# A change to a kernel

A Trainium2 kernel in Tile for eight cores. Each change is traced through the code before it is run; then its result is given, and at the end why.

## The inputs

From the reference program:

~~~python
kernel_name = 'mk_seq_postln_d1_jaxref_r8_d2a7df'
_drawn_inputs = setup_float32
def setup_float32(seed: int=0):
    np.random.seed(seed)
    _w = jnp.asarray
    def _L0_attn_setup():
        import jax, jax.numpy as jnp
        import numpy as np
        B, N, DIM = (2, 256, 128)
        H = 16
        HD = DIM // H
        key = jax.random.key(0)
        ks = jax.random.split(key, 4)
        x = jax.random.normal(ks[0], (B, N, DIM), dtype=jnp.float32)
        w_qkv = jax.random.normal(ks[1], (DIM, 3 * DIM), dtype=jnp.float32) / np.sqrt(DIM)
        w_proj = jax.random.normal(ks[2], (DIM, DIM), dtype=jnp.float32) / np.sqrt(DIM)
        b_proj = jax.random.normal(ks[3], (DIM,), dtype=jnp.float32) * 0.01
        return {'x': x, 'w_qkv': w_qkv, 'w_proj': w_proj, 'b_proj': b_proj}
    _L0_attn_in = _L0_attn_setup()
    def _L0_ffn_setup():
        import jax, jax.numpy as jnp
        import numpy as np
        D_MODEL = 128
        H_SHARED = 256
        H_ROUTED = 128
        N_EXPERTS = 8
        TOP_K = 2
        key = jax.random.key(0)
        ks = jax.random.split(key, 8)
        B, T = (2, 256)
        sc_d = 1.0 / np.sqrt(D_MODEL)
        sc_hs = 1.0 / np.sqrt(H_SHARED)
        sc_hr = 1.0 / np.sqrt(H_ROUTED)
        return {'x': jax.random.normal(ks[0], (B, T, D_MODEL), dtype=jnp.float32), 'router_w': jax.random.normal(ks[1], (N_EXPERTS, D_MODEL), dtype=jnp.float32) * sc_d, 'router_bias': jnp.zeros((N_EXPERTS,), dtype=jnp.float32), 'sw1': jax.random.normal(ks[2], (D_MODEL, H_SHARED), dtype=jnp.float32) * sc_d, 'sw3': jax.random.normal(ks[3], (D_MODEL, H_SHARED), dtype=jnp.float32) * sc_d, 'sw2': jax.random.normal(ks[4], (H_SHARED, D_MODEL), dtype=jnp.float32) * sc_hs, 'ew1': jax.random.normal(ks[5], (N_EXPERTS, D_MODEL, H_ROUTED), dtype=jnp.float32) * sc_d, 'ew2': jax.random.normal(ks[6], (N_EXPERTS, H_ROUTED, D_MODEL), dtype=jnp.float32) * sc_hr}
    _L0_ffn_in = _L0_ffn_setup()
    _d = {'L0_attn_x': _L0_attn_in['x'], 'L0_attn_w_qkv': _L0_attn_in['w_qkv'], 'L0_attn_w_proj': _L0_attn_in['w_proj'], 'L0_attn_b_proj': _L0_attn_in['b_proj'], 'L0_ffn_router_w': _L0_ffn_in['router_w'], 'L0_ffn_router_bias': _L0_ffn_in['router_bias'], 'L0_ffn_sw1': _L0_ffn_in['sw1'], 'L0_ffn_sw3': _L0_ffn_in['sw3'], 'L0_ffn_sw2': _L0_ffn_in['sw2'], 'L0_ffn_ew1': _L0_ffn_in['ew1'], 'L0_ffn_ew2': _L0_ffn_in['ew2']}
    _x0 = _d['L0_attn_x']
    _d['L0_attn_x'] = jax.random.normal(jax.random.fold_in(jax.random.key(0), 1), (8, 1024, 128), dtype=_x0.dtype)
    del _x0
    return _d
def setup_float32(seed=0):
    import zlib
    import numpy as np
    out = dict(_drawn_inputs(seed))
    spreads = {'L0_ffn_router_bias': (0.0, 0.1)}
    factors = {}
    for name, (base, spread) in spreads.items():
        noise = np.random.default_rng([zlib.crc32(name.encode()), seed]).standard_normal(out[name].shape)
        drawn = base * np.exp(spread * noise) if base else spread * noise
        out[name] = jnp.asarray(drawn.astype(out[name].dtype))
    for name, factor in factors.items():
        out[name] = (out[name] * factor).astype(out[name].dtype)
    return out
def setup_inputs():
    return {k: jnp.asarray(v).astype(jnp.bfloat16) for k, v in setup_float32(0).items()}
~~~

## The kernel

This version passes the check below.

~~~python
import concourse.tile as tile
from concourse import bass, mybir
from concourse.masks import make_identity
from concourse.kernels.custom_comms.mesh import tile_mesh_allgather_device
BF = mybir.dt.bfloat16
F32 = mybir.dt.float32
I32 = mybir.dt.int32
I16 = mybir.dt.int16
ACTF = mybir.ActivationFunctionType
OP = mybir.AluOpType
ET = mybir.EngineType
NT = 1024
H = 16
HD = 8
D = 128
E = 8
LOG2E = 1.4426950408889634
LN2 = 0.6931471805599453
QS = (HD ** -0.5) * LOG2E * 128.0
ESC = LN2 / 128.0
PA = 0.33203125
PB = 0.66796875
BLOCKS = [(0, 4), (4, 2), (6, 2)]
NDVE = [[2, 8, 8, 8], [2, 2, 2, 2], [2, 2, 2, 0]]
def input_shard_spec():
    return {"L0_attn_x": (("core_a", "core_b", "hbm"), None, None)}
def kernel(tc, ins, outs):
    nc = tc.nc
    out = outs[0]
    x = ins["L0_attn_x"]
    with (
        tc.sbuf_pool(name="const", bufs=1) as cp,
        tc.sbuf_pool(name="pp", bufs=8) as pp,
        tc.sbuf_pool(name="dp", bufs=4) as dp,
        tc.sbuf_pool(name="work", bufs=2) as wp,
        tc.psum_pool(name="psa", bufs=2) as psa,
        tc.psum_pool(name="psd", bufs=1) as psd,
        tc.psum_pool(name="pav", bufs=1) as pav,
        tc.psum_pool(name="pm", bufs=2) as pm,
        tc.tile_pool(name="dr", bufs=2, space=bass.MemoryType.DRAM) as dr,
        tc.manual_schedule(engines={ET.PE, ET.Activation}),
    ):
        X = cp.tile([128, 8, D], BF, name="X")
        xr = x[0].rearrange("(p t) c -> p t c", t=8)
        W = cp.tile([128, 384], BF, name="W")
        nc.sync.dma_start(out=X[:, 0:4, :], in_=xr[:, 0:4, :])
        nc.scalar.dma_start(out=W[:], in_=ins["L0_attn_w_qkv"][:, :])
        nc.sync.dma_start(out=X[:, 4:8, :], in_=xr[:, 4:8, :])
        rw8 = cp.tile([8, 128], BF, name="rw8")
        nc.sync.dma_start(out=rw8[:], in_=ins["L0_ffn_router_w"][:, :])
        rbias = cp.tile([128, 8], BF, name="rbias")
        nc.sync.dma_start(out=rbias[:], in_=ins["L0_ffn_router_bias"][:].unsqueeze(0).to_broadcast([128, 8]))
        bproj = cp.tile([1, D], BF, name="bproj")
        nc.sync.dma_start(out=bproj[:], in_=ins["L0_attn_b_proj"][:].unsqueeze(0))
        Wp = cp.tile([128, D], BF, name="Wp")
        nc.sync.dma_start(out=Wp[:], in_=ins["L0_attn_w_proj"][:, :])
        sw1 = cp.tile([128, 256], BF, name="sw1")
        nc.sync.dma_start(out=sw1[:], in_=ins["L0_ffn_sw1"][:, :])
        sw3 = cp.tile([128, 256], BF, name="sw3")
        nc.sync.dma_start(out=sw3[:], in_=ins["L0_ffn_sw3"][:, :])
        sw2 = cp.tile([128, 2, D], BF, name="sw2")
        nc.sync.dma_start(out=sw2[:], in_=ins["L0_ffn_sw2"].rearrange("(k p) d -> p k d", p=128))
        ew1 = cp.tile([128, E, 128], BF, name="ew1")
        nc.sync.dma_start(out=ew1[:], in_=ins["L0_ffn_ew1"].rearrange("e d h -> d e h"))
        ew2 = cp.tile([128, E, D], BF, name="ew2")
        nc.sync.dma_start(out=ew2[:], in_=ins["L0_ffn_ew2"].rearrange("e h d -> h e d"))
        ident = cp.tile([128, 128], BF, name="ident")
        make_identity(nc, ident[:])
        Wpad = cp.tile([128, 2, H, 32], BF, name="Wpad")
        nc.vector.memset(Wpad[:], 0.0)
        identf = cp.tile([128, 128], F32, name="identf")
        make_identity(nc, identf[:])
        ones1 = cp.tile([1, 128], BF, name="ones1")
        nc.vector.memset(ones1[:], 1.0)
        magic = cp.tile([128, 4], I32, name="magic")
        nc.vector.memset(magic[:], 0x5F3759DF)
        Va = cp.tile([128, 8, H, 32], BF, name="Va")
        nc.gpsimd.memset(Va[:], 1.0)
        VA = cp.tile([128, 8, H, 32], BF, name="VA")
        VB = cp.tile([128, 8, H, 32], BF, name="VB")
        nc.gpsimd.memset(VA[:], PA)
        nc.gpsimd.memset(VB[:], PB)
        xT = cp.tile([128, 8, 128], BF, name="xT")
        xTf = xT[:].rearrange("c t p -> c (t p)")
        QT = cp.tile([128, 4, NT], BF, name="QT")
        KT = cp.tile([128, 4, NT], BF, name="KT")
        def xpose(hf, eng):
            xps = pm.tile([128, 4, 128], BF, name="xps", tag="m")
            for t in range(4):
                nc.tensor.transpose(xps[:, t, :], X[:, hf * 4 + t, :], ident[:])
            if eng == "a":
                nc.scalar.copy(xT[:, hf * 4:hf * 4 + 4, :], xps[:])
            else:
                nc.vector.tensor_copy(out=xT[:, hf * 4:hf * 4 + 4, :], in_=xps[:])
        def emit_qk(g, qk, half, eng, pool=pm, tag="m"):
            p = pool.tile([128, 512], F32, name="qkps", tag=tag)
            lhs = Wpad[:, qk, 4 * g:4 * g + 4, :].rearrange("c j d -> c (j d)")
            nc.tensor.matmul(p[:], lhsT=lhs, rhs=xTf[:, half * 512:half * 512 + 512], start=True, stop=True)
            o = (QT if qk == 0 else KT)[:, g, half * 512:half * 512 + 512]
            sc = QS if qk == 0 else 1.0
            if eng == "a":
                nc.scalar.activation(out=o, in_=p[:], func=ACTF.Copy, scale=sc)
            elif qk == 0:
                nc.vector.tensor_scalar(out=o, in0=p[:], scalar1=sc, scalar2=None, op0=OP.mult)
            else:
                nc.vector.tensor_copy(out=o, in_=p[:])
        def emit_v(hf):
            vps = pm.tile([128, 4, 128], F32, name="vps", tag="m")
            for t in range(4):
                nc.tensor.matmul(vps[:, t, :], lhsT=xT[:, hf * 4 + t, :], rhs=W[:, 256:384], start=True, stop=True)
            k = slice(hf * 4, hf * 4 + 4)
            nc.vector.tensor_copy(out=Va[:, k, :, 0:8], in_=vps[:].rearrange("p t (h d) -> p t h d", h=H))
            nc.gpsimd.tensor_scalar(out=VA[:, k, :, 0:8], in0=Va[:, k, :, 0:8], scalar1=PA, scalar2=1.0, op0=OP.mult, op1=OP.mult)
            nc.gpsimd.tensor_scalar(out=VB[:, k, :, 0:8], in0=Va[:, k, :, 0:8], scalar1=PB, scalar2=1.0, op0=OP.mult, op1=OP.mult)
        O = cp.tile([128, 8, H, HD], BF, name="O")
        def rsqrt(dst, var, n):
            a = wp.tile([128, n], F32, name="rs_a")
            nc.vector.tensor_scalar(out=a[:], in0=var, scalar1=1e-5, scalar2=None, op0=OP.add)
            b = wp.tile([128, n], I32, name="rs_b")
            nc.vector.tensor_scalar(out=b[:], in0=a[:].bitcast(I32), scalar1=1, scalar2=None, op0=OP.logical_shift_right)
            nc.vector.tensor_tensor(out=dst.bitcast(I32), in0=magic[:, 0:n], in1=b[:], op=OP.subtract)
            for _ in range(2):
                c = wp.tile([128, n], F32, name="rs_c")
                nc.vector.tensor_tensor(out=c[:], in0=dst, in1=dst, op=OP.mult)
                nc.vector.scalar_tensor_tensor(out=c[:], in0=c[:], scalar=-0.5, in1=a[:], op0=OP.mult, op1=OP.mult)
                nc.vector.scalar_tensor_tensor(out=dst, in0=c[:], scalar=1.5, in1=dst, op0=OP.add, op1=OP.mult)
        def layernorm(dst, y, n):
            st = wp.tile([128, n, 6], F32, name="ln_st")
            mv = wp.tile([128, n, 2], F32, name="ln_mv")
            rs = wp.tile([128, n], F32, name="ln_rs")
            for t in range(n):
                nc.vector.bn_stats(out=st[:, t, :], in_=y[:, t, :])
            for t in range(n):
                nc.vector.bn_aggr(out=mv[:, t, :], in_=st[:, t, :])
            rsqrt(rs[:], mv[:, :, 1], n)
            for t in range(n):
                nc.vector.tensor_scalar(
                    out=dst[:, t, :], in0=y[:, t, :], scalar1=mv[:, t, 0:1], scalar2=rs[:, t:t + 1],
                    op0=OP.subtract, op1=OP.mult,
                )
        def ffn(t0, T, mode):
            N = T * 128
            ds = lambda i: bass.ts(i, 128)
            sx = str(T)
            def bank(shape, dt, name):
                return pm.tile(shape, dt, name=name, tag="m")
            atp = bank([128, T, 128], BF, "atp")
            for t in range(T):
                nc.tensor.transpose(atp[:, t, :], O[:, t0 + t, :, :].rearrange("p h d -> p (h d)"), ident[:])
            aT = wp.tile([128, T, 128], BF, name="aT" + sx)
            nc.vector.tensor_copy(out=aT[:], in_=atp[:])
            yield 2
            yp = bank([128, T, D], F32, "yp")
            for t in range(T):
                nc.tensor.matmul(yp[:, t, :], lhsT=ident[:], rhs=X[:, t0 + t, :], start=True, stop=False)
                nc.tensor.matmul(yp[:, t, :], lhsT=ones1[:], rhs=bproj[:], start=False, stop=False)
                nc.tensor.matmul(yp[:, t, :], lhsT=aT[:, t, :], rhs=Wp[:], start=False, stop=True)
            y1 = wp.tile([128, T, D], F32, name="y1" + sx, bufs=1)
            layernorm(y1, yp, T)
            yield 5
            ytp = bank([128, T, 128], F32, "ytp")
            for t in range(T):
                nc.tensor.transpose(ytp[:, t, :], y1[:, t, :], identf[:])
            yT = wp.tile([128, N], BF, name="yT" + sx, bufs=1)
            yTf = wp.tile([128, T, 128], F32, name="yTf" + sx, bufs=1)
            if mode == "tail":
                nc.scalar.copy(yT[:], ytp[:].rearrange("d t p -> d (t p)"))
                nc.vector.tensor_copy(out=yTf[:], in_=ytp[:])
            else:
                nc.vector.tensor_copy(out=yTf[:], in_=ytp[:])
                nc.gpsimd.tensor_copy(out=yT[:], in_=yTf[:].rearrange("d t p -> d (t p)"))
            yield 3
            rp = bank([128, T, E], F32, "rp")
            for t in range(T):
                nc.tensor.matmul(rp[:, t, :], lhsT=yTf[:, t, :], rhs=rwT[:], start=True, stop=True)
            yield 1
            th = wp.tile([128, T, E], F32, name="th" + sx)
            nc.scalar.activation(out=th[:], in_=rp[:], func=ACTF.Tanh, scale=0.5)
            s = wp.tile([128, T, E], F32, name="s" + sx)
            nc.vector.tensor_scalar(out=s[:], in0=th[:], scalar1=0.5, scalar2=0.5, op0=OP.mult, op1=OP.add)
            sel = wp.tile([128, T, E], F32, name="sel" + sx)
            nc.vector.tensor_tensor(out=sel[:], in0=s[:], in1=rbf[:].unsqueeze(1).to_broadcast([128, T, E]), op=OP.add)
            top = wp.tile([128, T, 8], F32, name="top" + sx)
            for t in range(T):
                nc.vector.max(out=top[:, t, :], in_=sel[:, t, :])
            nc.vector.memset(top[:, :, 2:8], -3.0e38)
            rep = wp.tile([128, T, E], F32, name="rep" + sx)
            for t in range(T):
                nc.vector.match_replace(out=rep[:, t, :], in_to_replace=top[:, t, :], in_values=sel[:, t, :], imm_value=-3.3e38)
            mask = wp.tile([128, T, E], F32, name="mask" + sx)
            nc.vector.tensor_tensor(out=mask[:], in0=rep[:], in1=sel[:], op=OP.not_equal)
            gs = wp.tile([128, T, E], F32, name="gs" + sx)
            nc.vector.tensor_tensor(out=gs[:], in0=mask[:], in1=s[:], op=OP.mult)
            den = wp.tile([128, T], F32, name="den" + sx)
            nc.vector.tensor_reduce(out=den[:], in_=gs[:], axis=mybir.AxisListType.X, op=OP.add)
            ok = wp.tile([128, T], F32, name="ok" + sx)
            nc.vector.tensor_scalar(out=ok[:], in0=den[:], scalar1=1e-9, scalar2=None, op0=OP.is_gt)
            de = wp.tile([128, T], F32, name="de" + sx)
            nc.vector.tensor_scalar(out=de[:], in0=den[:], scalar1=1e-9, scalar2=None, op0=OP.add)
            rc = wp.tile([128, T], F32, name="rc" + sx)
            nc.vector.reciprocal(out=rc[:], in_=de[:])
            nc.vector.tensor_tensor(out=rc[:], in0=rc[:], in1=ok[:], op=OP.mult)
            hh = wp.tile([128, T], F32, name="hh" + sx)
            nc.vector.tensor_scalar(out=hh[:], in0=ok[:], scalar1=-0.5, scalar2=0.5, op0=OP.mult, op1=OP.add)
            c1 = wp.tile([128, T, E], F32, name="c1" + sx)
            nc.vector.tensor_tensor(out=c1[:], in0=gs[:], in1=rc[:].unsqueeze(2).to_broadcast([128, T, E]), op=OP.mult)
            c2 = wp.tile([128, T, E], F32, name="c2" + sx)
            nc.vector.tensor_tensor(out=c2[:], in0=mask[:], in1=hh[:].unsqueeze(2).to_broadcast([128, T, E]), op=OP.mult)
            comb = wp.tile([128, T, E], BF, name="comb" + sx)
            nc.vector.tensor_tensor(out=comb[:], in0=c1[:], in1=c2[:], op=OP.add)
            SH = wp.tile([128, 2, N], BF, name="SH" + sx, bufs=1)
            def shared(k):
                ap_ = bank([128, N], F32, "ap_")
                nc.tensor.matmul(ap_[:], lhsT=sw1[:, k * 128:k * 128 + 128], rhs=yT[:], start=True, stop=True)
                bp = bank([128, N], F32, "bp")
                nc.tensor.matmul(bp[:], lhsT=sw3[:, k * 128:k * 128 + 128], rhs=yT[:], start=True, stop=True)
                yield 1
                ta = wp.tile([128, N], F32, name="ta" + sx, bufs=1)
                nc.scalar.activation(out=ta[:], in_=ap_[:], func=ACTF.Tanh, scale=0.5)
                u = wp.tile([128, N], F32, name="u" + sx, bufs=1)
                nc.vector.scalar_tensor_tensor(out=u[:], in0=ta[:], scalar=1.0, in1=ap_[:], op0=OP.add, op1=OP.mult)
                nc.vector.scalar_tensor_tensor(out=SH[:, k, :], in0=u[:], scalar=0.5, in1=bp[:], op0=OP.mult, op1=OP.mult)
                yield 3
            G = wp.tile([128, E, N], BF, name="G" + sx, bufs=1)
            GC = wp.tile([128, E, N], BF, name="GC" + sx, bufs=1)
            per = 1024 // N
            def gelu_mm(e0):
                hp = psa.tile([128, per, N], F32, name="hp" + sx, tag="s")
                for i in range(per):
                    nc.tensor.matmul(hp[:, i, :], lhsT=ew1[:, e0 + i, :], rhs=yT[:], start=True, stop=True)
                return hp
            def gelu_act(e0, hp):
                nc.scalar.activation(out=G[:, e0:e0 + per, :], in_=hp[:], func=ACTF.Gelu)
            def gelus():
                for e0 in range(0, E, per):
                    gelu_act(e0, gelu_mm(e0))
            if mode == "tail":
                yield 0
                gelus()
            for k in range(2):
                yield from shared(k)
            if mode == "tail":
                for e in range(E):
                    cb = bank([128, T, 128], F32, "cb")
                    for t in range(T):
                        nc.tensor.matmul(cb[:, t, :], lhsT=comb[:, t, e:e + 1].to_broadcast([128, 128]), rhs=ident[:], start=True, stop=True)
                    nc.vector.tensor_tensor(out=GC[:, e, :], in0=G[:, e, :], in1=cb[:].rearrange("m t p -> m (t p)"), op=OP.mult)
            else:
                ctp = bank([T * E, 128], BF, "ctp")
                nc.tensor.transpose(ctp[:], comb[:].rearrange("p t e -> p (t e)"), ident[:])
                cts = wp.tile([T * E, 128], BF, name="cts" + sx)
                nc.vector.tensor_copy(out=cts[:], in_=ctp[:])
                cbd = dr.tile([T * E, 128], BF, name="cbd" + sx)
                nc.sync.dma_start(out=cbd[:], in_=cts[:])
                cbs = wp.tile([128, T, E, 128], BF, name="cbs" + sx, bufs=1)
                nc.sync.dma_start(out=cbs[:].rearrange("q t e p -> q (t e) p"), in_=cbd[:].unsqueeze(0).to_broadcast([128, T * E, 128]))
                if mode == "late":
                    yield "late"
                else:
                    yield 6
                if mode == "late":
                    gelus()
                else:
                    for e0 in range(0, E, per):
                        inject.append((lambda e0=e0: gelu_mm(e0), lambda hp, e0=e0: gelu_act(e0, hp)))
                    yield 6
                for e in range(E):
                    eng = nc.gpsimd if e % 3 == 2 else nc.vector
                    eng.tensor_tensor(out=GC[:, e, :].rearrange("h (t p) -> h t p", t=T), in0=G[:, e, :].rearrange("h (t p) -> h t p", t=T), in1=cbs[:, :, e, :], op=OP.mult)
                yield 6
            op_ = bank([128, T, D], F32, "op_")
            for t in range(T):
                nc.tensor.matmul(op_[:, t, :], lhsT=yT[:, ds(t)], rhs=ident[:], start=True, stop=False)
                for k in range(2):
                    nc.tensor.matmul(op_[:, t, :], lhsT=SH[:, k, ds(t)], rhs=sw2[:, k, :], start=False, stop=False)
                for e in range(E):
                    nc.tensor.matmul(op_[:, t, :], lhsT=GC[:, e, ds(t)], rhs=ew2[:, e, :], start=False, stop=(e == E - 1))
            zo = wp.tile([128, T, D], BF, name="zo" + sx)
            layernorm(zo, op_, T)
            ev = wp.tile([128, 8, T * D], BF, name="ev" + sx, bufs=1)
            tile_mesh_allgather_device(
                tc, ev[:], zo[:].rearrange("p t c -> p (t c)"), "R p f -> S p R f", replica_groups=[list(range(8))])
            nc.sync.dma_start(
                out=out.rearrange("r (p t) c -> p r t c", t=8)[:, :, t0:t0 + T, :],
                in_=ev[:].rearrange("p r (t c) -> p r t c", t=T))
            yield 0
        steps = []
        for b, (t0, T) in enumerate(BLOCKS):
            r = 4 // T
            for g in range(4):
                slots = [(b, g, kg, j) for kg in range(8 // r) for j in range(4)]
                nd = NDVE[b][g]
                lim = len(slots) - 4
                dv = set()
                for i in range(nd):
                    dv.add(int((i + 0.5) * lim / nd))
                acts = [s for i, s in enumerate(slots) if i not in dv]
                dves = [(i, s) for i, s in enumerate(slots) if i in dv]
                assert len(acts) % 2 == 0
                for i in range(0, len(acts), 2):
                    pos = slots.index(acts[i + 1])
                    dd = []
                    while dves and dves[0][0] <= pos:
                        dd.append(dves.pop(0)[1])
                    steps.append(dict(b=b, g=g, acts=acts[i:i + 2], dves=dd, last=(i + 2 >= len(acts))))
                assert not dves
        NS = len(steps)
        S = {}
        def score(dst, slot):
            b, g, kg, j = slot
            t0, T = BLOCKS[b]
            r, w = 4 // T, T * 128
            R = slice(32 * j, 32 * j + 32)
            for kk in range(r):
                kt = kg * r + kk
                nc.tensor.matmul(
                    dst[:, kk * w:kk * w + w], lhsT=KT[R, g, kt * 128:kt * 128 + 128],
                    rhs=QT[R, g, t0 * 128:t0 * 128 + w], start=True, stop=True)
        def scores(i):
            t = psa.tile([128, 2, 512], F32, name="sc", tag="s")
            for u, slot in enumerate(steps[i]["acts"]):
                score(t[:, u, :], slot)
            S[i] = t
            SD[i] = []
            for slot in steps[i]["dves"]:
                td = psd.tile([128, 512], F32, name="sd", tag="d")
                score(td[:], slot)
                SD[i].append(td)
        SD = {}
        avt = {}
        cnt = {}
        def av(slot, rhs_list):
            b, g, kg, j = slot
            t0, T = BLOCKS[b]
            r, w = 4 // T, T * 128
            if (b, g) not in avt:
                avt[(b, g)] = pav.tile([128, 512], F32, name="avt", tag="av")
            A = avt[(b, g)]
            h = 4 * g + j
            for kk in range(r):
                kt = kg * r + kk
                c = cnt.get((b, g, j), 0)
                cnt[(b, g, j)] = c + 1
                for n, (V, P) in enumerate(rhs_list):
                    nc.tensor.matmul(
                        A[32 * j:32 * j + 32, 0:w], lhsT=V[:, kt, h, :], rhs=P[:, kk * w:kk * w + w],
                        start=(c == 0 and n == 0), stop=(c == 7 and n == len(rhs_list) - 1),
                        tile_position=(0, 32 * j))
        def finish_group(b, g):
            t0, T = BLOCKS[b]
            w = T * 128
            A = avt.pop((b, g))
            As = wp.tile([128, 512], BF, name="As")
            nc.vector.tensor_copy(out=As[:, 0:w], in_=A[:, 0:w])
            return As
        def finish_group2(b, g, As):
            t0, T = BLOCKS[b]
            tp = pm.tile([128, T, 4, 32], BF, name="tp", tag="m")
            for t in range(T):
                nc.tensor.transpose(tp[:, t, :, :].rearrange("p j d -> p (j d)"), As[:, t * 128:t * 128 + 128], ident[:])
            rec = wp.tile([128, T, 4, 1], F32, name="rec" + str(T))
            nc.vector.reciprocal(out=rec[:], in_=tp[:, :, :, 8:9])
            nc.vector.tensor_tensor(
                out=O[:, t0:t0 + T, 4 * g:4 * g + 4, :], in0=tp[:, :, :, 0:8],
                in1=rec[:].to_broadcast([128, T, 4, 8]), op=OP.mult)
        inject = []
        inflight = []
        nxt = [0]
        def prefetch():
            if inject:
                mm, act = inject.pop(0)
                inflight.append((None, act, mm()))
            elif nxt[0] < NS:
                scores(nxt[0])
                inflight.append((nxt[0], None, None))
                nxt[0] += 1
        xpose(0, "v")
        nc.vector.tensor_copy(
            out=Wpad[:, :, :, 0:8],
            in_=W[:, 0:256].rearrange("c (q h d) -> c q h d", q=2, h=H),
        )
        emit_qk(0, 0, 0, "v", psd, "d")
        emit_qk(0, 1, 0, "a", pav, "av")
        prefetch()
        prefetch()
        xpose(1, "v")
        emit_v(0)
        emit_qk(0, 1, 1, "v")
        pend = [lambda: emit_v(1)]
        for g in range(1, 4):
            for a in ((0, 0), (1, 0), (1, 1)):
                pend.append(lambda g=g, a=a: emit_qk(g, a[0], a[1], "v"))
        for g in range(4):
            pend.append(lambda g=g: emit_qk(g, 0, 1, "v"))
        rwT = cp.tile([128, 8], F32, name="rwT")
        rbf = cp.tile([128, 8], F32, name="rbf")
        def misc_setup():
            rwp = pm.tile([128, 8], BF, name="rwp", tag="m")
            nc.tensor.transpose(rwp[:], rw8[:], ident[0:8, 0:8])
            nc.vector.tensor_copy(out=rwT[:], in_=rwp[:])
            nc.vector.tensor_copy(out=rbf[:], in_=rbias[:])
        pend.append(misc_setup)
        avq = []
        gens = []
        wait = 0
        fin = []
        for i in range(NS):
            st = steps[i]
            while inflight[0][0] is None:
                _, act, hp = inflight.pop(0)
                act(hp)
                prefetch()
            inflight.pop(0)
            P = pp.tile([128, 2, 512], BF, name="P")
            nc.scalar.activation(out=P[:], in_=S.pop(i)[:], func=ACTF.Exp, scale=ESC)
            for u, slot in enumerate(st["acts"]):
                avq.append((i + 1, slot, [(Va, P[:, u, :])]))
            for slot, td in zip(st["dves"], SD.pop(i)):
                ib = dp.tile([128, 512], I16, name="ib")
                nc.vector.tensor_scalar(out=ib[:], in0=td[:], scalar1=16256.0, scalar2=0.0, op0=OP.add, op1=OP.max)
                mb = dp.tile([128, 512], I16, name="mb")
                nc.vector.tensor_scalar(out=mb[:], in0=ib[:], scalar1=0x7F, scalar2=0x3F80, op0=OP.bitwise_and, op1=OP.bitwise_or)
                eb = dp.tile([128, 512], I16, name="eb")
                nc.vector.tensor_scalar(out=eb[:], in0=ib[:], scalar1=0x7F80, scalar2=None, op0=OP.bitwise_and)
                em = dp.tile([128, 512], BF, name="em")
                nc.vector.tensor_tensor(out=em[:], in0=ib[:].bitcast(BF), in1=mb[:].bitcast(BF), op=OP.mult)
                avq.append((i + 4, slot, [(VA, em), (VB, eb[:].bitcast(BF))]))
            prefetch()
            if pend:
                pend.pop(0)()
            if st["last"] or i % 2 == 1:
                flush = st["last"]
                rest = []
                for item in avq:
                    if flush or item[0] <= i + 1:
                        av(item[1], item[2])
                    else:
                        rest.append(item)
                avq[:] = rest
            if st["last"]:
                fin.append((i + 2, st["b"], st["g"], finish_group(st["b"], st["g"])))
            while fin and (fin[0][0] <= i or i == NS - 1):
                _, b, g, As = fin.pop(0)
                finish_group2(b, g, As)
                if g == 3 and b < 2:
                    gens.append([i + 3, ffn(BLOCKS[b][0], BLOCKS[b][1], "mid" if b == 0 else "late")])
            if gens and gens[0][0] != "late" and gens[0][0] <= i:
                n = next(gens[0][1], None)
                if n is None:
                    gens.pop(0)
                else:
                    gens[0][0] = n if n == "late" else i + n
        for _, gen in gens:
            for _ in gen:
                pass
        for _ in ffn(BLOCKS[2][0], BLOCKS[2][1], "tail"):
            pass
~~~

## The check

Each version is built for the chip and then run in the instruction-level simulator with its race detector on. The run must end, and the outputs must be finite and agree with the reference within bounds. A version can fail by a data race, a semaphore race, a deadlock, NaN or inf, wrong values, a read of memory that it has not written, or a refusal by the build. The simulator fills memory that was never written with NaN and refuses most reads of bytes that still belong to an earlier tile. Tile gives a tile its slot at its first write; tiles of one tag take their slots in the order in which the code first writes them, while other ready work may be reordered; a deadlock over slots is found when the kernel is built.

## Change 1, to the kernel above

~~~diff
--- before.py
+++ after.py
@@ -21,7 +21,7 @@
 PA = 0.33203125
 PB = 0.66796875
 BLOCKS = [(0, 4), (4, 2), (6, 2)]
-NDVE = [[2, 8, 8, 8], [2, 2, 2, 2], [2, 2, 2, 0]]
+NDVE = [[4, 6, 6, 6], [2, 2, 2, 2], [2, 2, 2, 0]]
 def input_shard_spec():
     return {"L0_attn_x": (("core_a", "core_b", "hbm"), None, None)}
 def kernel(tc, ins, outs):
@@ -31,12 +31,12 @@
     with (
         tc.sbuf_pool(name="const", bufs=1) as cp,
         tc.sbuf_pool(name="pp", bufs=8) as pp,
-        tc.sbuf_pool(name="dp", bufs=4) as dp,
+        tc.sbuf_pool(name="dp", bufs=6) as dp,
         tc.sbuf_pool(name="work", bufs=2) as wp,
         tc.psum_pool(name="psa", bufs=2) as psa,
-        tc.psum_pool(name="psd", bufs=1) as psd,
+        tc.psum_pool(name="psd", bufs=2) as psd,
         tc.psum_pool(name="pav", bufs=1) as pav,
-        tc.psum_pool(name="pm", bufs=2) as pm,
+        tc.psum_pool(name="pm", bufs=1) as pm,
         tc.tile_pool(name="dr", bufs=2, space=bass.MemoryType.DRAM) as dr,
         tc.manual_schedule(engines={ET.PE, ET.Activation}),
     ):
@@ -66,14 +66,12 @@
         nc.sync.dma_start(out=ew2[:], in_=ins["L0_ffn_ew2"].rearrange("e h d -> h e d"))
         ident = cp.tile([128, 128], BF, name="ident")
         make_identity(nc, ident[:])
-        Wpad = cp.tile([128, 2, H, 32], BF, name="Wpad")
-        nc.vector.memset(Wpad[:], 0.0)
         identf = cp.tile([128, 128], F32, name="identf")
         make_identity(nc, identf[:])
         ones1 = cp.tile([1, 128], BF, name="ones1")
         nc.vector.memset(ones1[:], 1.0)
-        magic = cp.tile([128, 4], I32, name="magic")
-        nc.vector.memset(magic[:], 0x5F3759DF)
+        mhalf = cp.tile([128, 4], F32, name="mhalf")
+        nc.gpsimd.memset(mhalf[:], -0.5)
         Va = cp.tile([128, 8, H, 32], BF, name="Va")
         nc.gpsimd.memset(Va[:], 1.0)
         VA = cp.tile([128, 8, H, 32], BF, name="VA")
@@ -83,7 +81,13 @@
         xT = cp.tile([128, 8, 128], BF, name="xT")
         xTf = xT[:].rearrange("c t p -> c (t p)")
         QT = cp.tile([128, 4, NT], BF, name="QT")
-        KT = cp.tile([128, 4, NT], BF, name="KT")
+        Qd = cp.tile([128, NT], BF, name="Qd")
+        KT = cp.tile([128, NT], BF, name="KT")
+        hsel = cp.tile([128, 4], F32, name="hsel")
+        nc.vector.tensor_reduce(
+            out=hsel[:], in_=identf[:].rearrange("p (g j d) -> p j g d", g=4, j=4), axis=mybir.AxisListType.XY, op=OP.add)
+        qsel = cp.tile([128, 1], F32, name="qsel")
+        nc.vector.tensor_scalar(out=qsel[:], in0=hsel[:, 0:1], scalar1=QS, scalar2=None, op0=OP.mult)
         def xpose(hf, eng):
             xps = pm.tile([128, 4, 128], BF, name="xps", tag="m")
             for t in range(4):
@@ -92,18 +96,25 @@
                 nc.scalar.copy(xT[:, hf * 4:hf * 4 + 4, :], xps[:])
             else:
                 nc.vector.tensor_copy(out=xT[:, hf * 4:hf * 4 + 4, :], in_=xps[:])
-        def emit_qk(g, qk, half, eng, pool=pm, tag="m"):
+        def proj_qk(qk, half, pool, tag):
             p = pool.tile([128, 512], F32, name="qkps", tag=tag)
-            lhs = Wpad[:, qk, 4 * g:4 * g + 4, :].rearrange("c j d -> c (j d)")
-            nc.tensor.matmul(p[:], lhsT=lhs, rhs=xTf[:, half * 512:half * 512 + 512], start=True, stop=True)
-            o = (QT if qk == 0 else KT)[:, g, half * 512:half * 512 + 512]
-            sc = QS if qk == 0 else 1.0
+            nc.tensor.matmul(p[:], lhsT=W[:, qk * 128:qk * 128 + 128], rhs=xTf[:, half * 512:half * 512 + 512], start=True, stop=True)
+            return p
+        def emit_k(half, eng, pool=pm, tag="m"):
+            p = proj_qk(1, half, pool, tag)
+            o = KT[:, half * 512:half * 512 + 512]
             if eng == "a":
-                nc.scalar.activation(out=o, in_=p[:], func=ACTF.Copy, scale=sc)
-            elif qk == 0:
-                nc.vector.tensor_scalar(out=o, in0=p[:], scalar1=sc, scalar2=None, op0=OP.mult)
+                nc.scalar.copy(o, p[:])
             else:
                 nc.vector.tensor_copy(out=o, in_=p[:])
+        def emit_q(half, first, pool=pm, tag="m"):
+            p = proj_qk(0, half, pool, tag)
+            c = slice(half * 512, half * 512 + 512)
+            if first:
+                nc.vector.tensor_scalar(out=QT[:, 0, c], in0=p[:], scalar1=qsel[:], scalar2=None, op0=OP.mult)
+            nc.vector.tensor_scalar(out=Qd[:, c], in0=p[:], scalar1=QS, scalar2=None, op0=OP.mult)
+            for j in range(1 if first else 0, 4):
+                nc.gpsimd.tensor_scalar(out=QT[:, j, c], in0=Qd[:, c], scalar1=hsel[:, j:j + 1], scalar2=1.0, op0=OP.mult, op1=OP.mult)
         def emit_v(hf):
             vps = pm.tile([128, 4, 128], F32, name="vps", tag="m")
             for t in range(4):
@@ -113,17 +124,6 @@
             nc.gpsimd.tensor_scalar(out=VA[:, k, :, 0:8], in0=Va[:, k, :, 0:8], scalar1=PA, scalar2=1.0, op0=OP.mult, op1=OP.mult)
             nc.gpsimd.tensor_scalar(out=VB[:, k, :, 0:8], in0=Va[:, k, :, 0:8], scalar1=PB, scalar2=1.0, op0=OP.mult, op1=OP.mult)
         O = cp.tile([128, 8, H, HD], BF, name="O")
-        def rsqrt(dst, var, n):
-            a = wp.tile([128, n], F32, name="rs_a")
-            nc.vector.tensor_scalar(out=a[:], in0=var, scalar1=1e-5, scalar2=None, op0=OP.add)
-            b = wp.tile([128, n], I32, name="rs_b")
-            nc.vector.tensor_scalar(out=b[:], in0=a[:].bitcast(I32), scalar1=1, scalar2=None, op0=OP.logical_shift_right)
-            nc.vector.tensor_tensor(out=dst.bitcast(I32), in0=magic[:, 0:n], in1=b[:], op=OP.subtract)
-            for _ in range(2):
-                c = wp.tile([128, n], F32, name="rs_c")
-                nc.vector.tensor_tensor(out=c[:], in0=dst, in1=dst, op=OP.mult)
-                nc.vector.scalar_tensor_tensor(out=c[:], in0=c[:], scalar=-0.5, in1=a[:], op0=OP.mult, op1=OP.mult)
-                nc.vector.scalar_tensor_tensor(out=dst, in0=c[:], scalar=1.5, in1=dst, op0=OP.add, op1=OP.mult)
         def layernorm(dst, y, n):
             st = wp.tile([128, n, 6], F32, name="ln_st")
             mv = wp.tile([128, n, 2], F32, name="ln_mv")
@@ -132,18 +132,28 @@
                 nc.vector.bn_stats(out=st[:, t, :], in_=y[:, t, :])
             for t in range(n):
                 nc.vector.bn_aggr(out=mv[:, t, :], in_=st[:, t, :])
-            rsqrt(rs[:], mv[:, :, 1], n)
+            ve = wp.tile([128, n], F32, name="ln_ve")
+            nc.gpsimd.tensor_scalar(out=ve[:], in0=mv[:, :, 1], scalar1=1.0, scalar2=1e-5, op0=OP.mult, op1=OP.add)
+            nc.gpsimd.tensor_tensor(out=rs[:], in0=ve[:], in1=mhalf[:, 0:n], op=OP.pow)
             for t in range(n):
                 nc.vector.tensor_scalar(
                     out=dst[:, t, :], in0=y[:, t, :], scalar1=mv[:, t, 0:1], scalar2=rs[:, t:t + 1],
                     op0=OP.subtract, op1=OP.mult,
                 )
+        tail = [False]
+        rot = [0]
+        def newbank(shape, dt, name):
+            if not tail[0]:
+                return pm.tile(shape, dt, name=name, tag="m")
+            rot[0] += 1
+            pool, tag = [(pm, "m"), (psd, "d"), (psd, "d")][rot[0] % 3]
+            return pool.tile(shape, dt, name=name, tag=tag)
         def ffn(t0, T, mode):
             N = T * 128
             ds = lambda i: bass.ts(i, 128)
             sx = str(T)
             def bank(shape, dt, name):
-                return pm.tile(shape, dt, name=name, tag="m")
+                return newbank(shape, dt, name)
             atp = bank([128, T, 128], BF, "atp")
             for t in range(T):
                 nc.tensor.transpose(atp[:, t, :], O[:, t0 + t, :, :].rearrange("p h d -> p (h d)"), ident[:])
@@ -212,15 +222,16 @@
             def shared(k):
                 ap_ = bank([128, N], F32, "ap_")
                 nc.tensor.matmul(ap_[:], lhsT=sw1[:, k * 128:k * 128 + 128], rhs=yT[:], start=True, stop=True)
-                bp = bank([128, N], F32, "bp")
-                nc.tensor.matmul(bp[:], lhsT=sw3[:, k * 128:k * 128 + 128], rhs=yT[:], start=True, stop=True)
                 yield 1
                 ta = wp.tile([128, N], F32, name="ta" + sx, bufs=1)
                 nc.scalar.activation(out=ta[:], in_=ap_[:], func=ACTF.Tanh, scale=0.5)
                 u = wp.tile([128, N], F32, name="u" + sx, bufs=1)
                 nc.vector.scalar_tensor_tensor(out=u[:], in0=ta[:], scalar=1.0, in1=ap_[:], op0=OP.add, op1=OP.mult)
+                yield 3
+                bp = bank([128, N], F32, "bp")
+                nc.tensor.matmul(bp[:], lhsT=sw3[:, k * 128:k * 128 + 128], rhs=yT[:], start=True, stop=True)
                 nc.vector.scalar_tensor_tensor(out=SH[:, k, :], in0=u[:], scalar=0.5, in1=bp[:], op0=OP.mult, op1=OP.mult)
-                yield 3
+                yield 2
             G = wp.tile([128, E, N], BF, name="G" + sx, bufs=1)
             GC = wp.tile([128, E, N], BF, name="GC" + sx, bufs=1)
             per = 1024 // N
@@ -254,20 +265,13 @@
                 nc.sync.dma_start(out=cbd[:], in_=cts[:])
                 cbs = wp.tile([128, T, E, 128], BF, name="cbs" + sx, bufs=1)
                 nc.sync.dma_start(out=cbs[:].rearrange("q t e p -> q (t e) p"), in_=cbd[:].unsqueeze(0).to_broadcast([128, T * E, 128]))
-                if mode == "late":
-                    yield "late"
-                else:
-                    yield 6
-                if mode == "late":
-                    gelus()
-                else:
-                    for e0 in range(0, E, per):
-                        inject.append((lambda e0=e0: gelu_mm(e0), lambda hp, e0=e0: gelu_act(e0, hp)))
-                    yield 6
-                for e in range(E):
-                    eng = nc.gpsimd if e % 3 == 2 else nc.vector
-                    eng.tensor_tensor(out=GC[:, e, :].rearrange("h (t p) -> h t p", t=T), in0=G[:, e, :].rearrange("h (t p) -> h t p", t=T), in1=cbs[:, :, e, :], op=OP.mult)
-                yield 6
+                yield "late"
+                for e0 in range(0, E, per):
+                    gelu_act(e0, gelu_mm(e0))
+                    for e in range(e0, e0 + per):
+                        eng = nc.gpsimd if e % 2 else nc.vector
+                        eng.tensor_tensor(out=GC[:, e, :].rearrange("h (t p) -> h t p", t=T), in0=G[:, e, :].rearrange("h (t p) -> h t p", t=T), in1=cbs[:, :, e, :], op=OP.mult)
+                    yield "gelu"
             op_ = bank([128, T, D], F32, "op_")
             for t in range(T):
                 nc.tensor.matmul(op_[:, t, :], lhsT=yT[:, ds(t)], rhs=ident[:], start=True, stop=False)
@@ -307,61 +311,69 @@
         NS = len(steps)
         S = {}
         def score(dst, slot):
-            b, g, kg, j = slot
+            b, j, kg, g = slot
             t0, T = BLOCKS[b]
             r, w = 4 // T, T * 128
-            R = slice(32 * j, 32 * j + 32)
+            R = slice(32 * g, 32 * g + 32)
             for kk in range(r):
                 kt = kg * r + kk
                 nc.tensor.matmul(
-                    dst[:, kk * w:kk * w + w], lhsT=KT[R, g, kt * 128:kt * 128 + 128],
-                    rhs=QT[R, g, t0 * 128:t0 * 128 + w], start=True, stop=True)
-        def scores(i):
+                    dst[:, kk * w:kk * w + w], lhsT=KT[R, kt * 128:kt * 128 + 128],
+                    rhs=QT[R, j, t0 * 128:t0 * 128 + w], start=True, stop=True)
+        def act_scores(i):
             t = psa.tile([128, 2, 512], F32, name="sc", tag="s")
             for u, slot in enumerate(steps[i]["acts"]):
                 score(t[:, u, :], slot)
-            S[i] = t
-            SD[i] = []
-            for slot in steps[i]["dves"]:
-                td = psd.tile([128, 512], F32, name="sd", tag="d")
-                score(td[:], slot)
-                SD[i].append(td)
-        SD = {}
+            return t
+        def dve_scores(slot):
+            td = psd.tile([128, 512], F32, name="sd", tag="d")
+            score(td[:], slot)
+            ib = dp.tile([128, 512], I16, name="ib")
+            nc.vector.tensor_scalar(out=ib[:], in0=td[:], scalar1=16256.0, scalar2=0.0, op0=OP.add, op1=OP.max)
+            mb = dp.tile([128, 512], I16, name="mb")
+            nc.vector.tensor_scalar(out=mb[:], in0=ib[:], scalar1=0x7F, scalar2=0x3F80, op0=OP.bitwise_and, op1=OP.bitwise_or)
+            eb = dp.tile([128, 512], I16, name="eb")
+            nc.vector.tensor_scalar(out=eb[:], in0=ib[:], scalar1=0x7F80, scalar2=None, op0=OP.bitwise_and)
+            em = dp.tile([128, 512], BF, name="em")
+            nc.vector.tensor_tensor(out=em[:], in0=ib[:].bitcast(BF), in1=mb[:].bitcast(BF), op=OP.mult)
+            return [(VA, em), (VB, eb[:].bitcast(BF))]
         avt = {}
         cnt = {}
-        def av(slot, rhs_list):
-            b, g, kg, j = slot
-            t0, T = BLOCKS[b]
-            r, w = 4 // T, T * 128
-            if (b, g) not in avt:
-                avt[(b, g)] = pav.tile([128, 512], F32, name="avt", tag="av")
-            A = avt[(b, g)]
-            h = 4 * g + j
-            for kk in range(r):
-                kt = kg * r + kk
-                c = cnt.get((b, g, j), 0)
-                cnt[(b, g, j)] = c + 1
-                for n, (V, P) in enumerate(rhs_list):
-                    nc.tensor.matmul(
-                        A[32 * j:32 * j + 32, 0:w], lhsT=V[:, kt, h, :], rhs=P[:, kk * w:kk * w + w],
-                        start=(c == 0 and n == 0), stop=(c == 7 and n == len(rhs_list) - 1),
-                        tile_position=(0, 32 * j))
-        def finish_group(b, g):
+        def avs(items):
+            byg = {}
+            for (b, j, kg, g), rhs_list in items:
+                t0, T = BLOCKS[b]
+                r, w = 4 // T, T * 128
+                if (b, j) not in avt:
+                    avt[(b, j)] = pav.tile([128, 512], F32, name="avt", tag="av")
+                for kk in range(r):
+                    c = cnt.get((b, j, g), 0)
+                    cnt[(b, j, g)] = c + 1
+                    for n, (V, P) in enumerate(rhs_list):
+                        byg.setdefault(g, []).append(
+                            (avt[(b, j)][32 * g:32 * g + 32, 0:w], V[:, kg * r + kk, 4 * g + j, :], P[:, kk * w:kk * w + w],
+                             c == 0 and n == 0, c == 7 and n == len(rhs_list) - 1, (0, 32 * g)))
+            while byg:
+                for g in sorted(byg):
+                    o, l, rr, st_, sp_, pos = byg[g].pop(0)
+                    nc.tensor.matmul(o, lhsT=l, rhs=rr, start=st_, stop=sp_, tile_position=pos)
+                byg = {g: v for g, v in byg.items() if v}
+        def finish_group(b, j):
             t0, T = BLOCKS[b]
             w = T * 128
-            A = avt.pop((b, g))
+            A = avt.pop((b, j))
             As = wp.tile([128, 512], BF, name="As")
             nc.vector.tensor_copy(out=As[:, 0:w], in_=A[:, 0:w])
             return As
-        def finish_group2(b, g, As):
+        def finish_group2(b, j, As):
             t0, T = BLOCKS[b]
-            tp = pm.tile([128, T, 4, 32], BF, name="tp", tag="m")
-            for t in range(T):
-                nc.tensor.transpose(tp[:, t, :, :].rearrange("p j d -> p (j d)"), As[:, t * 128:t * 128 + 128], ident[:])
+            tp = newbank([128, T, 4, 32], BF, "tp")
+            for t in range(T):
+                nc.tensor.transpose(tp[:, t, :, :].rearrange("p g d -> p (g d)"), As[:, t * 128:t * 128 + 128], ident[:])
             rec = wp.tile([128, T, 4, 1], F32, name="rec" + str(T))
             nc.vector.reciprocal(out=rec[:], in_=tp[:, :, :, 8:9])
             nc.vector.tensor_tensor(
-                out=O[:, t0:t0 + T, 4 * g:4 * g + 4, :], in0=tp[:, :, :, 0:8],
+                out=O[:, t0:t0 + T, :, :].rearrange("p t (g j) d -> p t j g d", j=4)[:, :, j], in0=tp[:, :, :, 0:8],
                 in1=rec[:].to_broadcast([128, T, 4, 8]), op=OP.mult)
         inject = []
         inflight = []
@@ -371,27 +383,15 @@
                 mm, act = inject.pop(0)
                 inflight.append((None, act, mm()))
             elif nxt[0] < NS:
-                scores(nxt[0])
-                inflight.append((nxt[0], None, None))
+                inflight.append((nxt[0], None, act_scores(nxt[0])))
                 nxt[0] += 1
         xpose(0, "v")
-        nc.vector.tensor_copy(
-            out=Wpad[:, :, :, 0:8],
-            in_=W[:, 0:256].rearrange("c (q h d) -> c q h d", q=2, h=H),
-        )
-        emit_qk(0, 0, 0, "v", psd, "d")
-        emit_qk(0, 1, 0, "a", pav, "av")
+        emit_q(0, True, psd, "d")
+        emit_k(0, "a", pav, "av")
         prefetch()
         prefetch()
         xpose(1, "v")
-        emit_v(0)
-        emit_qk(0, 1, 1, "v")
-        pend = [lambda: emit_v(1)]
-        for g in range(1, 4):
-            for a in ((0, 0), (1, 0), (1, 1)):
-                pend.append(lambda g=g, a=a: emit_qk(g, a[0], a[1], "v"))
-        for g in range(4):
-            pend.append(lambda g=g: emit_qk(g, 0, 1, "v"))
+        emit_k(1, "v", psd, "d")
         rwT = cp.tile([128, 8], F32, name="rwT")
         rbf = cp.tile([128, 8], F32, name="rbf")
         def misc_setup():
@@ -399,10 +399,9 @@
             nc.tensor.transpose(rwp[:], rw8[:], ident[0:8, 0:8])
             nc.vector.tensor_copy(out=rwT[:], in_=rwp[:])
             nc.vector.tensor_copy(out=rbf[:], in_=rbias[:])
-        pend.append(misc_setup)
+        pend = [(0, lambda: emit_v(0)), (3, lambda: emit_v(1)), (6, lambda: emit_q(1, False)), (9, misc_setup)]
         avq = []
         gens = []
-        wait = 0
         fin = []
         for i in range(NS):
             st = steps[i]
@@ -410,48 +409,48 @@
                 _, act, hp = inflight.pop(0)
                 act(hp)
                 prefetch()
-            inflight.pop(0)
+            _, _, sc = inflight.pop(0)
             P = pp.tile([128, 2, 512], BF, name="P")
-            nc.scalar.activation(out=P[:], in_=S.pop(i)[:], func=ACTF.Exp, scale=ESC)
+            nc.scalar.activation(out=P[:], in_=sc[:], func=ACTF.Exp, scale=ESC)
             for u, slot in enumerate(st["acts"]):
                 avq.append((i + 1, slot, [(Va, P[:, u, :])]))
-            for slot, td in zip(st["dves"], SD.pop(i)):
-                ib = dp.tile([128, 512], I16, name="ib")
-                nc.vector.tensor_scalar(out=ib[:], in0=td[:], scalar1=16256.0, scalar2=0.0, op0=OP.add, op1=OP.max)
-                mb = dp.tile([128, 512], I16, name="mb")
-                nc.vector.tensor_scalar(out=mb[:], in0=ib[:], scalar1=0x7F, scalar2=0x3F80, op0=OP.bitwise_and, op1=OP.bitwise_or)
-                eb = dp.tile([128, 512], I16, name="eb")
-                nc.vector.tensor_scalar(out=eb[:], in0=ib[:], scalar1=0x7F80, scalar2=None, op0=OP.bitwise_and)
-                em = dp.tile([128, 512], BF, name="em")
-                nc.vector.tensor_tensor(out=em[:], in0=ib[:].bitcast(BF), in1=mb[:].bitcast(BF), op=OP.mult)
-                avq.append((i + 4, slot, [(VA, em), (VB, eb[:].bitcast(BF))]))
             prefetch()
-            if pend:
-                pend.pop(0)()
-            if st["last"] or i % 2 == 1:
-                flush = st["last"]
-                rest = []
-                for item in avq:
-                    if flush or item[0] <= i + 1:
-                        av(item[1], item[2])
-                    else:
-                        rest.append(item)
-                avq[:] = rest
-            if st["last"]:
-                fin.append((i + 2, st["b"], st["g"], finish_group(st["b"], st["g"])))
+            for slot in st["dves"]:
+                avq.append((i + 4, slot, dve_scores(slot)))
+            if pend and pend[0][0] <= i:
+                pend.pop(0)[1]()
+            key = next(((it[1][0], it[1][1]) for it in avq), None)
+            held = fin and fin[-1][1:3] != key and i < fin[-1][0]
+            if not held:
+                ready = [it for it in avq if it[0] <= i and (it[1][0], it[1][1]) == key]
+                avq = [it for it in avq if not any(it is x for x in ready)]
+                if i == NS - 1:
+                    ready, avq = ready + avq, []
+                avs([(it[1], it[2]) for it in ready])
+                if ready and not any((it[1][0], it[1][1]) == key for it in avq):
+                    b, j = key
+                    if sum(cnt.get((b, j, g), 0) for g in range(4)) == 32:
+                        fin.append((i + 2, b, j, finish_group(b, j)))
             while fin and (fin[0][0] <= i or i == NS - 1):
-                _, b, g, As = fin.pop(0)
-                finish_group2(b, g, As)
-                if g == 3 and b < 2:
-                    gens.append([i + 3, ffn(BLOCKS[b][0], BLOCKS[b][1], "mid" if b == 0 else "late")])
-            if gens and gens[0][0] != "late" and gens[0][0] <= i:
-                n = next(gens[0][1], None)
-                if n is None:
-                    gens.pop(0)
-                else:
-                    gens[0][0] = n if n == "late" else i + n
-        for _, gen in gens:
+                if i == NS - 1:
+                    tail[0] = True
+                _, b, j, As = fin.pop(0)
+                finish_group2(b, j, As)
+                if j == 3 and b < 2:
+                    gens.append([i + 3, ffn(BLOCKS[b][0], BLOCKS[b][1], "late")])
+            if gens:
+                for gn in gens:
+                    if gn[0] != "late" and gn[0] <= i:
+                        n = next(gn[1])
+                        gn[0] = n if n == "late" else i + n
+                        break
+        for gn in gens:
+            while gn[0] != "late":
+                gn[0] = next(gn[1])
+        bf = ffn(BLOCKS[2][0], BLOCKS[2][1], "tail")
+        la, lb = [gn[1] for gn in gens]
+        for gen in (la, la, bf, la, bf, la, lb, bf, lb, bf, la, bf, lb):
+            next(gen, None)
+        for gen in (la, lb, bf):
             for _ in gen:
                 pass
-        for _ in ffn(BLOCKS[2][0], BLOCKS[2][1], "tail"):
-            pass
~~~

### Trace

1. The diff hunk by hunk.
   - `NDVE[0]` becomes `[4, 6, 6, 6]`. `dp` goes from 4 to 6 bufs, `psd` from 1 to 2, `pm` from 2 to 1.
   - `Wpad` and `magic` go; `mhalf`, `Qd`, `hsel`, `qsel` arrive; `KT` shrinks to `[128, NT]`.
   - `emit_qk` becomes `proj_qk`, `emit_k`, `emit_q`.
   - `rsqrt` becomes a GpSimd `pow`. `newbank` rotates `pm` and `psd` in the tail.
   - `shared` takes `bp` after `u`. The non-tail path yields `"late"`, then `"gelu"` per chunk.
   - Slots become `(b, j, kg, g)`; `avs` interleaves row groups; DVE scores are issued with their consumers.
   - `pend` is timed. The end of the kernel interleaves the generators `la`, `lb`, `bf`.

2. PSUM: `psa` has two tiles of `[128, 2, 512]` F32, two banks each, so 4. With `psd` 2, `pav` 1 and `pm` 1 the total is 8 banks of 8. It fits. SBUF: `dp` grows by 2 x 4 x 1024 = 8192 B, `Qd` by 2048 B; `Wpad` gives back 2048 B and `KT` 6144 B. Growth is about 2 KiB, which is small.

3. Is the head mapping right? `W[:, qk * 128:qk * 128 + 128]` puts head 4g+j in rows 32g+8j to 32g+8j+7. `hsel[p, j]` sums the identity over g and d, so it is 1 exactly where row p belongs to j. `QT[R, j]` with `R = 32g..32g+31` is therefore Q with the other three heads zeroed, and contraction with `KT[R]` gives head 4g+j. `avs` takes `V[:, kt, 4 * g + j, :]` into rows 32g, and `finish_group2` writes through `"p t (g j) d -> p t j g d"` at j. The mapping holds.

4. Operands: GpSimd reads `Qd`, `hsel`, `mv`, `ve`, `mhalf`, all in SBUF, so the Trainium skill's rule that GpSimd cannot touch PSUM is kept. `qsel` is an F32 `[128, 1]` scalar used on VectorE. `QT[:, 0, c]` is written by VectorE for the first half and j = 1..3 by GpSimd from `Qd`. The second half comes from `emit_q(1, False)` at i = 6, long before block 1 reads it. All are written before use.

5. Step counts: block 0 has 14 + 13 + 13 + 13 = 53 steps; block 1 has 7 x 4 = 28; block 2 has 7 + 7 + 7 + 8 = 29. In a block 0 group of 13, DVE positions are 2, 7, 11, 16, 21, 25; the last falls in local step 10 and is ready at 14. The group finishes there, `finish_group2` runs at 16, and `ffn` starts at 19, which is 6 steps into the next block. Block 1's last DVE slot is in local step 4, ready at 8; its `ffn` also starts 6 steps into block 2.

6. Do `P` or `dp` run out? Around a boundary `held` delays one step, so `P` tiles from local steps 13 to 16 are live: 4 of 8. DVE products live at once number about 3 of 6. Last trip, i = NS-1: the previous group's `fin` expired at local step 3 of 8, so `held` is false; `ready + avq` flushes and the count reaches 32. This closes.

7. Does one `pm` slot lock in the main loop? `rp` and `ap_` are held over `yield 1`. A `tp` transpose may come between and stall PE until `th` or `ta` and `u` run. ACT reaches them after `Exp(i+1)`, whose scores were issued at step i-1, ahead of `tp`. No cycle. Could the two generators both be active? The waits 2+5+3+1+(1+3+2)+(1+3+2) sum to 23, and the starts lie 28 apart, so the first is at `"late"` before the second begins. The second starts at NS-23, so its last advance to `"late"` comes in the drain loop `while gn[0] != "late"`. This closes.

8. The end sequence is `(la, la, bf, la, bf, la, lb, bf, lb, bf, la, bf, lb)`. For `la`, T = 4 and `per` = 2, giving 4 gelu chunks. For `lb`, T = 2 and `per` = 4, giving 2 chunks. `bf` also has T = 2. The names carry `sx = str(T)`, so `lb` and `bf` both use `"yT2"`, `"y12"`, `"G2"`, `"SH2"`, and these keep `bufs=1`. Question: does `bf` write such a tile while `lb` still needs its own?

9. Walk of the positions:
   - 1, 2: `la` chunks 0 and 1.
   - 3: `bf` runs `atp`.
   - 4: `la` chunk 2.
   - 5: `bf` runs `yp` and layernorm into `"y12"`; the `y1` of `lb` was last read by its `ytp` transposes in the main loop, so that slot is free.
   - 6: `la` chunk 3.
   - 7: `lb` runs `gelu_act(0, gelu_mm(0))`.
   - 8: `bf` resumes at `ytp` and, with `mode == "tail"`, issues `nc.scalar.copy(yT[:], ...)` into `"yT2"`.
   - 9: `lb` runs `gelu_act(4, gelu_mm(4))`.
   - 13: `lb` would reach `op_` with `lhsT=yT[:, ds(t)]`.

10. The one slot of `"yT2"` belongs to the `yT` of `lb`, which was written before the end sequence. Its remaining readers after position 8 are `gelu_mm(4)` at position 9, through `rhs=yT[:]`, and the `op_` matmuls at position 13. So the copy at position 8 cannot get its slot until `op_` of `lb` is done.

11. Can that `op_` run while the copy waits? `op_` also reads `GC[:, e, ds(t)]` for e = 4..7, made from `G[:, 4:8, :]`, which `gelu_act(4, ...)` writes on ScalarE at position 9. `tc.manual_schedule(engines={ET.PE, ET.Activation})` keeps ScalarE in code order, so position 9's gelu stands behind position 8's copy. The circle is: copy of `bf` waits for release of the `yT` of `lb`; the release waits for `op_`; `op_` waits for `GC`; `GC` waits for the gelu; the gelu waits on the ScalarE queue behind the copy. The Trainium skill on PSUM states that ScalarE's queue is strict FIFO, so the engine offers no way around it either.

12. Does any extra slot open the circle? `yT = wp.tile([128, N], BF, name="yT" + sx, bufs=1)` is untouched, overriding the pool's 2. If the tag were the bare variable name, sharing would be wider and the wait no weaker. In the old ending each generator was drained before the tail `ffn` began, so the reuse was harmless there.

13. Remaining places: `"G2"` and `"SH2"` of `bf` come later and would meet the same wait on `lb`. The bank rotation in the tail, `pm`, `psd`, `psd`, is never the first obstacle. Whether `OP.pow` on GpSimd is accepted is not settled by the Trainium skill; the deliberate use of an enum operation on F32 SBUF tiles gives no concrete sign of refusal.

14. Weighing: the head remap, the PSUM total and the main loop close. The circle over the single `"yT2"` slot does not depend on timing, since both engine orders are fixed by the code. It would be met when slots are assigned at build, before any value is computed. The forecast is a deadlock, with a small remainder for a refusal of the GpSimd `pow`.

Verdict before the run: it deadlocks (chance of passing: 4 in 100).

### Result

The version deadlocked.

~~~text
concourse.bass_interp.DeadlockException: Deadlock detected!
Tile yT2_2096 (needed by I-2098, InstTensorCopy from kernel.py::177) is waiting for a slot of tag 'yT2' (without tag= or offset=, a tile's tag is its name) of pool 'work' (bufs=1); all of that tag's slots are held by yT2_1745.
If the tiles on a line above must be live at the same time, raise bufs= for their tag or give some of them another tag.
Core 0, ins I-2099, InstTensorCopy from kernel.py::178 deadlocked waiting for instruction I-2098, InstTensorCopy from kernel.py::177 to complete in instruction I-2099
Core 0, ins I-2105, InstActivation from kernel.py::244 deadlocked waiting for instruction I-2098, InstTensorCopy from kernel.py::177 to start in instruction I-2105
Core 0, ins I-2106, InstTensorTensor from kernel.py::273 deadlocked waiting for instruction I-2105, InstActivation from kernel.py::244 to complete in instruction I-2106
Core 0, ins I-2107, InstTensorTensor from kernel.py::273 deadlocked waiting for instruction I-2105, InstActivation from kernel.py::244 to complete in instruction I-2107
Core 0, ins I-2111, InstMatmult from kernel.py::185 deadlocked waiting for instruction I-2099, InstTensorCopy from kernel.py::178 to complete in instruction I-2111
Core 0, ins I-2112, InstMatmult from kernel.py::185 deadlocked waiting for instruction I-2099, InstTensorCopy from kernel.py::178 to complete in instruction I-2112
Core 0, ins I-2112, InstMatmult from kernel.py::185 deadlocked waiting for instruction I-2111, InstMatmult from kernel.py::185 to start in instruction I-2112
Core 0, ins I-2114, InstMatmult from kernel.py::277 deadl
~~~

## Trying a fix

Steps 9 to 11 found this fault. `yT2_2096` is the tail generator's tile, `yT2_1745` that of `lb`; I-2098 is the copy at position 8 and I-2105 the gelu of position 9 behind it. The repair supplies a second `yT2` slot.

~~~diff
--- before.py
+++ after.py
@@ -172,5 +172,5 @@
             for t in range(T):
                 nc.tensor.transpose(ytp[:, t, :], y1[:, t, :], identf[:])
-            yT = wp.tile([128, N], BF, name="yT" + sx, bufs=1)
+            yT = wp.tile([128, N], BF, name="yT" + sx, bufs=2)
             yTf = wp.tile([128, T, 128], F32, name="yTf" + sx, bufs=1)
             if mode == "tail":
~~~

Only `lb` and `bf` write `yT2`, so two slots let the copy start before the `op_` of `lb`. The other single-slot tags close: `y12`, `yTf2`, `ta2` and `u2` of `lb` are read out before, while `G2`, `GC2`, `SH2` and `ev2` of `bf` are written after position 13. SBUF grows by 1536 bytes per partition, and a rough count stays below 180 KiB. The remaining risk is a fault in the simulated run, or the GpSimd `pow`, that the build deadlock hid. Chance of passing: 85 in 100.

The patched version passed the check.

The run confirms the cause: with two `yT2` slots the version builds and passes, GpSimd `pow` included. It was not run on a chip. The patch cures the fault for the check and keeps the interleaved ending. It gives up 1536 bytes per partition, of which 1024 go to `yT4`, a tag that only `la` writes. A block-specific name for `yT` would be another place to mend.

## Why change 1 failed

The deciding rule is Tile's: a tag's slot is released only after its tile's last access, here a read. The message shows it at work, with the tile of `lb` still holding the slot.

The old ending drained every generator before the tail `ffn`, which protected the same tile line.

TensorE likely closes a second circle: position 10's `rp` matmuls need the copy that waits for the refused one, and `lb`'s `op_` stands behind them. The second slot opens both.

On a chip. The build stops while the instructions are being ordered, so no program exists and nothing reaches a chip.

The trace in hindsight. The forecast was right, by the real cause. Steps 9 to 11 decided it: positions 8, 9 and 13 recount correctly.

Step 13 is false: "would meet the same wait on `lb`". Position 12 of `bf` stops at `yield 0`, so `G2` and `SH2` are first written after `lb`'s `op_` at position 13; no circle follows.

Step 1's "row groups" should be column groups: `tile_position=(0, 32 * g)`.

Step 11 omits the likely second circle through TensorE.

Step 12's doubt about the tag is settled by the message, which also shows that the bank rotation was not the first obstacle. The patched version keeps `op=OP.pow` on GpSimd and passes, so step 13's doubt about it is settled for the check.

To carry over. When a change interleaves generators that were drained one after another, list each tag that two of them share and compare the tiles live at once with its `bufs`. Where a first write needs a slot whose tile still has readers later in the code, check that neither those readers nor anything they need waits for that write, for example through data or through an engine whose order the code fixes. If one does, the tag needs another slot, one of the tiles needs another tag, or the order must change.
